# A change to a kernel

A Trainium2 kernel in raw Bass. Each change is traced through the code before it is run; then its result is given, and at the end why.

## The inputs

From the reference program:

~~~python
kernel_name = 'mk_adaln_d1_jaxref_r8_839fc0'
~~~

The reference program's inputs, by name, type and shape:

~~~text
L0_attn_x: float32 [16, 256, 128]
L0_attn_W_in: float32 [512, 128]
L0_attn_W_conv: float32 [256, 4]
L0_attn_b_conv: float32 [256]
L0_attn_W_x: float32 [48, 256]
L0_attn_W_dt: float32 [256, 16]
L0_attn_b_dt: float32 [256]
L0_attn_A_log: float32 [256, 16]
L0_attn_D: float32 [256]
L0_attn_rms_w: float32 [256]
L0_attn_W_out: float32 [128, 256]
L0_ffn_ln1_w: float32 [128]
L0_ffn_ln1_b: float32 [128]
L0_ffn_w_qkv: float32 [128, 384]
L0_ffn_w_proj: float32 [128, 128]
L0_ffn_ln2_w: float32 [128]
L0_ffn_ln2_b: float32 [128]
L0_ffn_gate_w: float32 [128, 8]
L0_ffn_gate_b: float32 [8]
L0_ffn_w1: float32 [8, 128, 512]
L0_ffn_w2: float32 [8, 512, 128]
L0_c: float32 [16, 128]
L0_wmod: float32 [128, 768]
~~~

## The kernel

This version passes the check below. Parts that the changes do not touch are left out, as marked.

~~~python
import concourse.bass as bass
from concourse import mybir
from contextlib import ExitStack
def adaln_block(nc, io, out):
    fp32 = mybir.dt.float32
    bf16 = mybir.dt.bfloat16
    ALU = mybir.AluOpType
    ACT = mybir.ActivationFunctionType
    AX = mybir.AxisListType
    B, D, T = io["x"].shape
    P = 128
    NH = io["w_inT"].shape[1] // P // 2
    NS = io["a_log"].shape[2]
    TAPS = io["w_conv"].shape[2]
    R = io["w_dtT"].shape[0]
    DK = 8
    NHD = D // DK
    HS = NHD // 2
    E = io["gate_w"].shape[1]
    HC = io["w1"].shape[2] // P
    NC = T // P
    U = 4
    NU = NS // U
    ZU = NH * U
    FILLS = NHD
# ... lines 26 to 32 left out
    with ctx:
# ... lines 34 to 36 left out
        S = {}
# ... lines 38 to 57 left out
        gate_w = sb("gate_w", [P, E])
        gate_b = sb("gate_b", [1, E])
        w1 = sb("w1", [P, E, HC * P])
        w2 = sb("w2", [P, E, HC, D])
# ... lines 62 to 68 left out
        mean_d = sb("mean_d", [P, P])
        mean_i = sb("mean_i", [P, P])
        pick = sb("pick", [96, 2 * NS, P], bf16)
        ones_row = sb("ones_row", [1, P])
        eps_ln = sb("eps_ln", [P, 1])
        eps_rms = sb("eps_rms", [P, 1])
# ... lines 75 to 77 left out
        rank_e = sb("rank_e", [P, E])
        x_all = sb("x_all", [P, B, T])
        xf_all = sb("xf_all", [P, B, T])
        mod_p = sb("mod_p", [P, 2])
        pcen = sb("pcen", [P, T])
        psq = sb("psq", [P, T])
        prs = sb("prs", [P, T])
        h1 = sb("h1", [P, T])
        xp = sb("xp", [P, NH, TAPS - 1 + T])
# ... lines 87 to 91 left out
        bc = sb("bc", [96, T], bf16)
# ... lines 93 to 96 left out
        dA = [sb(f"dA{k}", [P, ZU, T]) for k in range(2)]
        H = [sb(f"H{k}", [P, ZU, T]) for k in range(2)]
        mod_q = sb("mod_q", [P, 3])
        y_s = sb("y_s", [P, NH, T])
        qsq = sb("qsq", [P, NH, T])
        qrs = sb("qrs", [P, T])
        qcen = sb("qcen", [P, T])
        x1 = sb("x1", [P, T])
        h2 = sb("h2", [P, T])
        hn = sb("hn", [P, T])
# ... lines 107 to 110 left out
        mx = sb("mx", [P, NC, NHD])
# ... lines 112 to 116 left out
        yn = sb("yn", [P, NC, D])
        ynT = sb("ynT", [P, T])
        x2 = sb("x2", [P, T])
        fcen = sb("fcen", [P, T])
        fsq = sb("fsq", [P, T])
        frs = sb("frs", [P, T])
        def bank(k):
            return ctx.enter_context(nc.psum_tensor(f"bank{k}", [P, 512], fp32))
        pb, ring0, ring1, yb, qb, fb, s0, s1 = [bank(k) for k in range(8)]
# ... lines 126 to 134 left out
        loads = [(x_all, io["x"].rearrange("b d t -> d b t")), (w_inT, io["w_inT"]), (w_conv, io["w_conv"]),
# ... lines 136 to 141 left out
        with nc.Block() as block:
            @block.sync
            def _(sp):
                for tile, src in loads:
                    sp.dma_start(tile[:], src).then_inc(s_load, 16)
                sp.wait_ge(s_load, 16 * len(loads))
            @block.gpsimd
            def _(pool):
                nc.gpsimd.memset(ident[:], 0.0)
                nc.gpsimd.memset(mean_d[:], 1.0 / D)
                nc.gpsimd.memset(mean_i[:], 1.0 / (NH * P))
                nc.gpsimd.memset(pick[:], 0.0)
                nc.gpsimd.memset(ones_row[:], 1.0)
                nc.gpsimd.memset(eps_ln[:], 1e-5)
                nc.gpsimd.memset(eps_rms[:], 1e-6)
# ... lines 157 to 162 left out
                count = 1
                for part in range(3):
# ... lines 165 to 167 left out
                    count += 1
                    pool.wait_ge(s_const, count)
                nc.gpsimd.iota(rank_e[:], pattern=[[-1, E]], base=E, channel_multiplier=0,
                               allow_small_or_imprecise_dtypes=True)
                nc.gpsimd.tensor_copy(ident_b[:], ident[:]).then_inc(s_const, 1)
                assert count + 1 == CONSTS
            @block.scalar
            def _(act):
# ... lines 176 to 180 left out
                nc.scalar.activation(c_tmp[:, 1], c_tmp[:, 0], ACT.Exp, bias=zero[:], scale=-1.0).then_inc(s_silc, 1)
# ... lines 182 to 184 left out
                nc.scalar.activation(c_tmp[:, 1], c_tmp[:, 2], ACT.Exp, bias=zero[:], scale=-1.0).then_inc(s_silc, 1)
            @block.vector
            def _(dve):
                count = 0
                def link(ins):
                    nonlocal count
                    count += 1
                    ins.then_inc(s_mod, 1)
                    dve.wait_ge(s_mod, count)
                dve.wait_ge(s_load, 16 * len(loads))
                link(nc.vector.tensor_scalar(c_tmp[:, 0], cT[:], LEAST, None, ALU.max))
                nc.vector.memset(xp[:, :, 0:TAPS - 1], 0.0)
# ... lines 197 to 201 left out
                link(nc.vector.tensor_tensor(c_tmp[:, 0], cT[:], c_tmp[:, 1], ALU.mult))
                dve.wait_ge(s_setup, 1)
                link(nc.vector.tensor_copy(mods[:], yb[:, 0:6 * B].rearrange("p (m b) -> p m b", b=B)))
                for m in (1, 4):
                    nc.vector.tensor_scalar(mods[:, m], mods[:, m], 1.0, None, ALU.add)
                for k, m in enumerate((2, 5)):
                    link(nc.vector.tensor_scalar(c_tmp[:, 1], mods[:, m], -1.0, None, ALU.mult))
                    link(nc.vector.tensor_tensor(mods_abs[:, k], mods[:, m], c_tmp[:, 1], ALU.max))
                    link(nc.vector.tensor_scalar(mods_abs[:, k], mods_abs[:, k], 0.25, None, ALU.max))
                    link(nc.vector.tensor_scalar(c_tmp[:, 2], mods[:, m], 0.0, 2.0, ALU.is_ge, ALU.mult))
                    link(nc.vector.tensor_scalar(c_tmp[:, 2], c_tmp[:, 2], -1.0, None, ALU.add))
                    link(nc.vector.tensor_tensor(mods[:, m], c_tmp[:, 2], mods_abs[:, k], ALU.mult))
            @block.tensor
            def _(pe):
                pe.wait_ge(s_mod, 2)
                for m in range(6):
                    last = nc.tensor.matmul(yb[:, m * B:(m + 1) * B], w_mod[:, m], c_tmp[:, 0],
                                            start=True, stop=True)
                last.then_inc(s_setup, 1)
        for tag in ("ln1", "rms", "ln2", "at", "mo"):
            for step in ("mean", "cen", "sq", "var", "rs"):
                event(f"{tag}_{step}")
        for name, times in (
                ("h1", 1), ("xz_x", 1), ("xp", 1), ("xz_z", 1), ("z", 1), ("cut", 1), ("sig", 1), ("silu", 1),
                ("dbl", 1), ("bc", 1), ("dtp", 1), ("softp", 1), ("dt", 1), ("u", 1),
                ("zp", NU), ("zv", NU), ("dA", NU), ("Bb", 2 * NU), ("Bused", 2 * NU), ("Cb", 2 * NU),
                ("hc", 2 * NU), ("scan", NU), ("ysum", NU),
                ("yraw", 1), ("yout", 1), ("mix", 1), ("x1", 1), ("h2", 1), ("hn", 1), ("qk", 1), ("hi", 1),
                ("r1", 1), ("mid", 1), ("lo", 1), ("v", 1), ("vc", 1),
                ("smax", FILLS), ("mx", FILLS), ("mxT", 1), ("mxp", 1),
                ("st", FILLS), ("pt", FILLS), ("pv", 1),
                ("yn", 1), ("ynT", 1), ("ynTc", 1), ("proj", 1), ("x2", 1), ("fin", 1),
                ("act_p", 5), ("act_q", 3), ("act_f", 1), ("dve_p", 11), ("dve_q", 3), ("dve_m", 3), ("dve_f", 3)):
# ... lines 235 to 237 left out
        lg = sb("lg", [P, NC, E])
        key = sb("key", [P, NC, E])
        top = sb("top", [P, 2, NC])
        hot = sb("hot", [P, NC, E], bf16)
        xfc = H[0][:, 0]
        xm = dA[0]
        gel = [H[1][:, 2 * k:2 * k + 2] for k in range(4)]
        ot = [y_s[:, k] for k in range(2)]
        banks = [ring0, ring1, s0, s1]
        NP_ = E * HC // 2
        for name, times in (("m_x", 1), ("m_lg", 1), ("m_hot", 1), ("m_mask", E // 2), ("m_xm", E // 2),
                            ("m_up", NP_), ("m_gel", NP_), ("m_y", 1), ("m_out", 1), ("m_chv", 5)):
            event(name, times)
        s_store = ctx.enter_context(nc.semaphore("s_store"))
        def start_counts(sp):
# ... lines 253 to 277 stand in the diff
            return link
        def pipeline(eng, turn):
            turn(-1, False, False, True)
            turn(0, True, False, True)
            with eng.Fori(1, B - 1) as k:
                turn(k, True, True, True)
            turn(B - 1, True, True, False)
            turn(B, False, True, False)
        def token_block(t, k, shift=0):
            return t[:, bass.ds(k + shift, 1), :].rearrange("p a t -> p (a t)")
        def column(t, m, n, k, shift=0):
            return t[:, m:m + n, bass.ds(k + shift, 1)].rearrange("p m a -> p (m a)")
        with nc.Block() as block:
            @block.sync
            def _(sp):
                start_counts(sp)
        ZP = U
        with nc.Block() as block:
# ... lines 296 to 311 stand in the diff
                                    row = 64 * e + slot * DK
                                    sp.dma_start(stack[row:row + DK, qk],
                                                 qk_p[parts[qk]][64 * e:64 * e + DK * HS, qk]).then_inc(s_stack, 16)
                pipeline(sp, turn)
# ... lines 316 to 326 stand in the diff
                                last = nc.gpsimd.tensor_scalar(dA[g % 2][:, z, 1:T], dt_s[:, j, 1:T],
                                                               a_neg[:, j, n:n + 1], -10.0, ALU.mult, ALU.max)
                            last.then_inc(S["zp"], 1)
                pipeline(pool, turn)
            @block.scalar
# ... lines 332 to 395 stand in the diff
                        link_p(nc.scalar.activation(sp_a[:], sp_a[:], ACT.Exp, bias=zero[:], scale=-1.0))
# ... lines 397 to 407 stand in the diff
                pipeline(act, turn)
            @block.vector
            def _(dve):
# ... lines 411 to 449 stand in the diff
                                last = tt(h, h, r, ALU.mult)
                            last.then_inc(S["hc"], 1)
# ... lines 452 to 462 stand in the diff
                        tt(mx_p[:, 2], mx_r[:], mx_p[:, 1], ALU.subtract).then_inc(S["mxp"], 1)
                        link_m.close()
                    if scan:
                        exponents(0)
                        inputs(0)
                        exponents(1)
                    if att:
                        maxima(0, 4)
                    if scan:
                        states(0)
                    if att:
# ... lines 474 to 477 left out
                        exponents(2)
                    if att:
                        maxima(10, 16)
                        scaled_maxima()
                    if scan:
                        inputs(2)
                        states(2)
                        exponents(3)
                        inputs(3)
# ... lines 487 to 503 stand in the diff
                            last = tt(yn[:, c].rearrange("p (h v) -> p h v", v=DK), sums[:, c, :, 0:DK],
# ... lines 505 to 530 stand in the diff
                                if tap == 0:
                                    ins = ts(pz[:, j], src, w_conv[:, j, 0:1], b_conv[:, j:j + 1], ALU.mult, ALU.add)
# ... lines 533 to 558 stand in the diff
                        link_p(nc.vector.tensor_copy(bc[0:64], bc_v[0:64]))
# ... lines 560 to 581 stand in the diff
            @block.tensor
# ... lines 583 to 593 stand in the diff
                    def broadcast(name, g, q, first):
                        for n in range(2):
                            last = mm(ring[q][:, n * T:(n + 1) * T], pick[:, first + g * U + 2 * q + n], bc[:], start=True, stop=True)
# ... lines 597 to 631 stand in the diff
                                last = mm(to, PT[:, h % RD, m, c * P:(c + 1) * P], vA[:, m, h], start=m == 0, stop=m == NC - 1)
                        if h == NHD - 1:
                            last.then_inc(S["pv"], 1)
# ... lines 635 to 641 stand in the diff
                            ins.then_inc(S["st"], 1)
                            if h >= 1:
                                weigh(h - 1)
                        if last == NHD:
                            weigh(NHD - 1)
                    if scan:
# ... lines 648 to 654 stand in the diff
                    if att:
                        scores(4, 10)
                    if scan:
                        broadcast_b(1)
                        sum_states(0)
                        broadcast_c(1)
                    if att:
                        scores(10, 16)
                        transpose_maxima()
                    if scan:
                        broadcast_b(2)
                        sum_states(1)
                        broadcast_c(2)
                    if att:
                        pe.wait_ge(s_mrow, 16 * 6 * k)
                        weighed(0, 8)
                    if scan:
                        broadcast_b(3)
# ... lines 673 to 742 stand in the diff
                pipeline(pe, turn)
        with nc.Block() as block:
# ... lines 745 to 774 stand in the diff
                        last = nc.vector.scalar_tensor_tensor(key[:, c], lg[:, c], top[:, 0, c:c + 1], rank_e[:], ALU.is_equal, ALU.mult)
                    link(last)
                    link(nc.vector.tensor_reduce(top[:, 1], key[:], AX.X, ALU.max))
                    for c in range(NC):
# ... lines 779 to 788 stand in the diff
                    link.close()
# ... lines 790 to 824 stand in the diff
                        last.then_inc(S["m_up"], 1)
                        if f >= 2:
                            down(f - 2)
                    down(NP_ - 2)
                    down(NP_ - 1)
def kernel(**inputs):
    import numpy as np
    import concourse.bacc as bacc
    from concourse import mybir as mb
# ... lines 834 to 844 left out
    D = qkv.shape[0]
    data = {
        "x": a["L0_attn_x"].transpose(0, 2, 1),
        "w_inT": a["L0_attn_W_in"].T,
        "w_conv": halves(a["L0_attn_W_conv"]),
        "b_conv": halves(a["L0_attn_b_conv"]),
        "w_dbl": halves(np.concatenate([bc_cols, bc_cols, bc_cols], axis=1)),
# ... lines 852 to 872 left out
    for name, v in data.items():
        v = np.ascontiguousarray(v)
        arrays[f"in_{name}"] = v
        io[name] = nc.dram_tensor(f"in_{name}", v.shape, mb.dt.from_np(v.dtype), kind="ExternalInput").ap()
# ... lines 877 to 880 left out
~~~

## The check

Each version is built for the chip and then run in the instruction-level simulator with its race detector on. The run must end, and the outputs must be finite and agree with the reference within bounds. A version can fail by a data race, a semaphore race, a deadlock, NaN or inf, wrong values, a read of memory that it has not written, or a refusal by the build. The simulator fills memory that was never written with NaN and refuses most reads of bytes that still belong to an earlier tile.

## Change 1, to the kernel above

~~~diff
--- before.py
+++ after.py
@@ -253,25 +253,24 @@
             for name in per:
                 sp.sem_inc(S[name], 1)
             sp.sem_inc(s_store, 16)
-        def waits(eng, turn, shift=0):
+        def counts(eng, turn, shift=0):
             kept = {}
-            def wait(name, k=1):
+            def count(name, k=1):
                 n = per[name]
                 if isinstance(turn, int):
-                    eng.wait_ge(S[name], (turn + shift) * n + k + 1)
-                    return
+                    return (turn + shift) * n + k + 1
                 if n not in kept:
                     kept[n] = turn if n == 1 else eng.snap(turn * n)
-                eng.wait_ge(S[name], kept[n] + (shift * n + k + 1))
-            return wait
-        def chained(wait, name):
+                return kept[n] + (shift * n + k + 1)
+            return count
+        def chained(eng, at, name):
             count = 0
             def link(ins):
                 nonlocal count
                 count += 1
                 assert count <= per[name]
                 ins.then_inc(S[name], 1)
-                wait(name, count)
+                eng.wait_ge(S[name], at(name, count))
             def close():
                 assert count == per[name], (name, count)
             link.close = close
@@ -296,16 +295,16 @@
             @block.sync
             def _(sp):
                 def turn(k, scan, att, prep):
-                    wa = waits(sp, k, -1)
-                    wq = waits(sp, k)
-                    if att:
-                        wa("mxp")
+                    was = counts(sp, k, -1)
+                    now = counts(sp, k)
+                    if att:
+                        sp.wait_ge(S["mxp"], was("mxp"))
                         for e in range(2):
                             for part in range(3):
                                 row = 64 * e + KR + part
                                 sp.dma_start(stack[row:row + 1, 0], mx_p[e * HS:(e + 1) * HS, part]).then_inc(s_mrow, 16)
                     if scan:
-                        wq("lo")
+                        now("lo")
                         for qk in range(2):
                             for slot, parts in enumerate(SLOTS):
                                 for e in range(2):
@@ -316,11 +315,11 @@
             @block.gpsimd
             def _(pool):
                 def turn(k, scan, att, prep):
-                    wait = waits(pool, k)
-                    if scan:
-                        wait("dt")
+                    now = counts(pool, k)
+                    if scan:
+                        pool.wait_ge(S["dt"], now("dt"))
                         for g in range(NU):
-                            wait("scan", g - 1 if g >= 2 else 0)
+                            pool.wait_ge(S["scan"], now("scan", g - 1 if g >= 2 else 0))
                             nc.gpsimd.tensor_tensor(dA[g % 2][:, :, 0:1], zeros[:], zeros[:], ALU.add)
                             for z in range(ZP):
                                 j, n = z // U, g * U + z % U
@@ -332,64 +331,64 @@
             def _(act):
                 nc.scalar.preload_act_table_set("natural_log_exp_and_others")
                 def turn(k, scan, att, prep):
-                    wait, wa, wp = waits(act, k), waits(act, k, -1), waits(act, k, 1)
+                    now, was, then = counts(act, k), counts(act, k, -1), counts(act, k, 1)
                     two = "p (a t) -> p a t"
-                    def square(w, tag, source, result):
-                        w(f"{tag}_cen")
+                    def square(at, tag, source, result):
+                        act.wait_ge(S[f"{tag}_cen"], at(f"{tag}_cen"))
                         nc.scalar.activation(result, source, ACT.Square, bias=zero[:]).then_inc(S[f"{tag}_sq"], 1)
-                    def inverse_root(w, link, tag, variance, eps, result):
-                        w(f"{tag}_var")
+                    def inverse_root(at, link, tag, variance, eps, result):
+                        act.wait_ge(S[f"{tag}_var"], at(f"{tag}_var"))
                         link(nc.scalar.activation(result, variance, ACT.Ln, bias=eps))
                         nc.scalar.activation(result, result, ACT.Exp, bias=zero[:], scale=-0.5).then_inc(S[f"{tag}_rs"], 1)
                     def weights(first, last):
                         for f in range(first, last):
-                            wa("st", f + 1)
+                            act.wait_ge(S["st"], was("st", f + 1))
                             nc.scalar.activation(PT[:, f % RD], sbank[f % 2][:].rearrange(two, t=T), ACT.Exp,
                                                  bias=zero[:], scale=float(DK) ** -0.5).then_inc(S["pt"], 1)
-                    link_p, link_q, link_f = chained(wp, "act_p"), chained(wait, "act_q"), chained(wa, "act_f")
+                    link_p, link_q, link_f = chained(act, then, "act_p"), chained(act, now, "act_q"), chained(act, was, "act_f")
                     for g in range(NU):
                         if scan:
-                            wait("zp", g + 1)
-                            wait("zv", g + 1)
+                            act.wait_ge(S["zp"], now("zp", g + 1))
+                            act.wait_ge(S["zv"], now("zv", g + 1))
                             nc.scalar.activation(dA[g % 2][:, :, 1:T], dA[g % 2][:, :, 1:T], ACT.Exp,
                                                  bias=zero[:]).then_inc(S["dA"], 1)
                         if att and g >= 2:
                             weights((g - 2) * 8, (g - 1) * 8)
                     if prep:
-                        square(wp, "ln1", pcen[:], psq[:])
-                    if scan:
-                        square(wait, "rms", y_s[:], qsq[:])
-                    if att:
-                        wa("ynT")
+                        square(then, "ln1", pcen[:], psq[:])
+                    if scan:
+                        square(now, "rms", y_s[:], qsq[:])
+                    if att:
+                        act.wait_ge(S["ynT"], was("ynT"))
                         nc.scalar.activation(ynT[:], fb[:, 0:T], ACT.Copy).then_inc(S["ynTc"], 1)
                     if prep:
-                        inverse_root(wp, link_p, "ln1", pb[:, T:2 * T], eps_ln[:], prs[:])
-                    if scan:
-                        inverse_root(wait, link_q, "rms", yb[:, T:2 * T], eps_rms[:], qrs[:])
-                    if prep:
-                        wp("xz_x")
+                        inverse_root(then, link_p, "ln1", pb[:, T:2 * T], eps_ln[:], prs[:])
+                    if scan:
+                        inverse_root(now, link_q, "rms", yb[:, T:2 * T], eps_rms[:], qrs[:])
+                    if prep:
+                        act.wait_ge(S["xz_x"], then("xz_x"))
                         nc.scalar.activation(xp[:, :, TAPS - 1:], pb[:].rearrange(two, t=T), ACT.Copy).then_inc(S["xp"], 1)
                     if att:
-                        square(wa, "mo", fcen[:], fsq[:])
-                    if prep:
-                        wp("xz_z")
+                        square(was, "mo", fcen[:], fsq[:])
+                    if prep:
+                        act.wait_ge(S["xz_z"], then("xz_z"))
                         nc.scalar.activation(pz[:, NH:2 * NH], pb[:].rearrange(two, t=T), ACT.Copy).then_inc(S["z"], 1)
                     if scan:
-                        square(wait, "ln2", qcen[:], qsq[:, 0])
-                    if att:
-                        inverse_root(wa, link_f, "mo", fb[:, T:2 * T], eps_ln[:], frs[:])
+                        square(now, "ln2", qcen[:], qsq[:, 0])
+                    if att:
+                        inverse_root(was, link_f, "mo", fb[:, T:2 * T], eps_ln[:], frs[:])
                         link_f.close()
                     if prep:
-                        wp("cut")
+                        act.wait_ge(S["cut"], then("cut"))
                         link_p(nc.scalar.activation(pm[:], pm[:], ACT.Exp, bias=zero[:], scale=-1.0))
                         link_p(nc.scalar.activation(pm[:], pm[:], ACT.Ln, bias=one[:]))
                         nc.scalar.activation(pm[:], pm[:], ACT.Exp, bias=zero[:], scale=-1.0).then_inc(S["sig"], 1)
                     if scan:
-                        inverse_root(wait, link_q, "ln2", yb[:, T:2 * T], eps_ln[:], qrs[:])
-                        square(wait, "at", qcen[:], qsq[:, 1])
-                        inverse_root(wait, link_q, "at", yb[:, T:2 * T], eps_ln[:], qrs[:])
-                    if prep:
-                        wp("dtp")
+                        inverse_root(now, link_q, "ln2", yb[:, T:2 * T], eps_ln[:], qrs[:])
+                        square(now, "at", qcen[:], qsq[:, 1])
+                        inverse_root(now, link_q, "at", yb[:, T:2 * T], eps_ln[:], qrs[:])
+                    if prep:
+                        act.wait_ge(S["dtp"], then("dtp"))
                         for j in range(NH):
                             last = nc.scalar.activation(sp_a[:, j], pb[:, j * T:(j + 1) * T], ACT.Abs, bias=b_dt[:, j:j + 1])
                         link_p(last)
@@ -397,11 +396,11 @@
                         nc.scalar.activation(sp_a[:], sp_a[:], ACT.Ln, bias=one[:]).then_inc(S["softp"], 1)
                         link_p.close()
                     if scan:
-                        wait("qk")
+                        act.wait_ge(S["qk"], now("qk"))
                         nc.scalar.activation(qk_p[0][:], qb[:].rearrange(two, t=T), ACT.Copy).then_inc(S["hi"], 1)
-                        wait("r1")
+                        act.wait_ge(S["r1"], now("r1"))
                         nc.scalar.activation(qk_p[1][:], qk_r[:], ACT.Copy).then_inc(S["mid"], 1)
-                        wait("v")
+                        act.wait_ge(S["v"], now("v"))
                         nc.scalar.activation(vA[:, :, :, 0:DK], qb[:, 0:NC * D].rearrange("p (c h k) -> p c h k", c=NC, k=DK),
                                              ACT.Copy).then_inc(S["vc"], 1)
                         link_q.close()
@@ -411,39 +410,39 @@
                 tt, ts, stt = nc.vector.tensor_tensor, nc.vector.tensor_scalar, nc.vector.scalar_tensor_tensor
                 Hv = [t[:].rearrange("p (j n) t -> p j n t", j=NH) for t in H]
                 def turn(k, scan, att, prep):
-                    wait, wa, wp = waits(dve, k), waits(dve, k, -1), waits(dve, k, 1)
-                    link_p, link_q = chained(wp, "dve_p"), chained(wait, "dve_q")
-                    link_m, link_f = chained(wa, "dve_m"), chained(wa, "dve_f")
-                    def center(w, tag, source, mean, centered):
-                        w(f"{tag}_mean")
+                    now, was, then = counts(dve, k), counts(dve, k, -1), counts(dve, k, 1)
+                    link_p, link_q = chained(dve, then, "dve_p"), chained(dve, now, "dve_q")
+                    link_m, link_f = chained(dve, was, "dve_m"), chained(dve, was, "dve_f")
+                    def center(at, tag, source, mean, centered):
+                        dve.wait_ge(S[f"{tag}_mean"], at(f"{tag}_mean"))
                         tt(centered, source, mean, ALU.subtract).then_inc(S[f"{tag}_cen"], 1)
-                    def normed(w, link, tag, centered, scale):
-                        w(f"{tag}_rs")
+                    def normed(at, link, tag, centered, scale):
+                        dve.wait_ge(S[f"{tag}_rs"], at(f"{tag}_rs"))
                         link(tt(centered, centered, scale, ALU.mult))
                     def exponents(g):
                         if g >= 2:
-                            wait("scan", g - 1)
+                            dve.wait_ge(S["scan"], now("scan", g - 1))
                         for z in range(ZP, ZU):
                             j, n = z // U, g * U + z % U
                             last = ts(dA[g % 2][:, z, 1:T], dt_s[:, j, 1:T], a_neg[:, j, n:n + 1], -10.0, ALU.mult, ALU.max)
                         last.then_inc(S["zv"], 1)
                     def inputs(g):
-                        wait("ysum", g - 1 if g >= 2 else 0)
+                        dve.wait_ge(S["ysum"], now("ysum", g - 1 if g >= 2 else 0))
                         for q in range(2):
-                            wait("Bb", 2 * g + q + 1)
+                            dve.wait_ge(S["Bb"], now("Bb", 2 * g + q + 1))
                             r = ring[q][:].rearrange("p (n t) -> p n t", t=T)
                             for j in range(NH):
                                 last = tt(Hv[g % 2][:, j, 2 * q:2 * q + 2], u_s[:, j:j + 1].to_broadcast([P, 2, T]), r, ALU.mult)
                             last.then_inc(S["Bused"], 1)
                     def states(g):
-                        wait("Bused", 2 * g + 2)
-                        wait("dA", g + 1)
+                        dve.wait_ge(S["Bused"], now("Bused", 2 * g + 2))
+                        dve.wait_ge(S["dA"], now("dA", g + 1))
                         flat = H[g % 2][:].rearrange("p z t -> p (z t)")
                         nc.vector.tensor_tensor_scan(flat, dA[g % 2][:].rearrange("p z t -> p (z t)"), flat, 0.0,
                                                      ALU.mult, ALU.add).then_inc(S["scan"], 1)
-                        wait("scan", g + 1)
+                        dve.wait_ge(S["scan"], now("scan", g + 1))
                         for q in range(2):
-                            wait("Cb", 2 * g + q + 1)
+                            dve.wait_ge(S["Cb"], now("Cb", 2 * g + q + 1))
                             r = ring[q][:].rearrange("p (n t) -> p n t", t=T)
                             for j in range(NH):
                                 h = Hv[g % 2][:, j, 2 * q:2 * q + 2]
@@ -452,11 +451,11 @@
                     def maxima(first, last):
                         for f in range(first, last):
                             c, e, h = f // 8, f % 2, f // 2 % 4 * 2
-                            wa("smax", f + 1)
+                            dve.wait_ge(S["smax"], was("smax", f + 1))
                             nc.vector.tensor_reduce(mx[:, c, e * HS + h:e * HS + h + 2], sbank[f % 2][:].rearrange("p (g m) -> p g m", m=T),
                                                     AX.X, ALU.max).then_inc(S["mx"], 1)
                     def scaled_maxima():
-                        wa("mxT")
+                        dve.wait_ge(S["mxT"], was("mxT"))
                         link_m(nc.vector.tensor_copy(mx_p[:, 0], qb[0:NHD, 0:T]))
                         link_m(tt(mx_r[:], qb[0:NHD, 0:T], mx_p[:, 0], ALU.subtract))
                         link_m(nc.vector.tensor_copy(mx_p[:, 1], mx_r[:]))
@@ -487,17 +486,17 @@
                         states(3)
                     if prep:
                         link_p(nc.vector.tensor_copy(mod_p[:], column(mods, 0, 2, k, 1)))
-                        center(wp, "ln1", token_block(x_all, k, 1), pb[:, 0:T], pcen[:])
-                    if scan:
-                        wait("ysum", NU)
+                        center(then, "ln1", token_block(x_all, k, 1), pb[:, 0:T], pcen[:])
+                    if scan:
+                        dve.wait_ge(S["ysum"], now("ysum", NU))
                         for j in range(NH):
                             last = stt(y_s[:, j], sil[:, j], skip[:, j:j + 1], yb[:, j * T:(j + 1) * T], ALU.mult, ALU.add)
                         last.then_inc(S["yraw"], 1)
                         link_q(nc.vector.tensor_copy(mod_q[:], column(mods, 2, 3, k)))
-                        wait("yraw")
+                        dve.wait_ge(S["yraw"], now("yraw"))
                         tt(y_s[:], y_s[:], sil[:, NH:], ALU.mult).then_inc(S["rms_cen"], 1)
                     if att:
-                        wa("pv")
+                        dve.wait_ge(S["pv"], was("pv"))
                         sums = fb[:, 0:NC * NHD * V1].rearrange("p (c h v) -> p c h v", c=NC, v=V1)
                         link_f(nc.vector.reciprocal(rden[:], sums[:, :, :, DK]))
                         for c in range(NC):
@@ -505,26 +504,26 @@
                                       rden[:, c].rearrange("p (h a) -> p h a", a=1).to_broadcast([P, NHD, DK]), ALU.mult)
                         last.then_inc(S["yn"], 1)
                     if prep:
-                        normed(wp, link_p, "ln1", pcen[:], prs[:])
+                        normed(then, link_p, "ln1", pcen[:], prs[:])
                         ts(h1[:], pcen[:], mod_p[:, 1:2], mod_p[:, 0:1], ALU.mult, ALU.add).then_inc(S["h1"], 1)
                     if scan:
-                        wait("rms_cen")
-                        wait("rms_rs")
+                        dve.wait_ge(S["rms_cen"], now("rms_cen"))
+                        dve.wait_ge(S["rms_rs"], now("rms_rs"))
                         for j in range(NH):
                             last = stt(y_s[:, j], y_s[:, j], rms_w[:, j:j + 1], qrs[:], ALU.mult, ALU.mult)
                         last.then_inc(S["yout"], 1)
                     if att:
-                        wa("proj")
+                        dve.wait_ge(S["proj"], was("proj"))
                         tt(x2[:], h2[:], fb[:, 0:T], ALU.add).then_inc(S["x2"], 1)
                         link_f(nc.vector.tensor_copy(gb_f[:], column(mods, 5, 1, k, -1)))
                     if scan:
-                        wait("mix")
+                        dve.wait_ge(S["mix"], now("mix"))
                         stt(x1[:], yb[:, 0:T], mod_q[:, 0:1], token_block(x_all, k), ALU.mult, ALU.add).then_inc(S["x1"], 1)
                     if att:
-                        wa("x2")
-                        center(wa, "mo", x2[:], fb[:, 0:T], fcen[:])
-                    if prep:
-                        wp("xp")
+                        dve.wait_ge(S["x2"], was("x2"))
+                        center(was, "mo", x2[:], fb[:, 0:T], fcen[:])
+                    if prep:
+                        dve.wait_ge(S["xp"], then("xp"))
                         for tap in range(TAPS):
                             for j in range(NH):
                                 src = xp[:, j, tap:tap + T]
@@ -533,26 +532,26 @@
                                 else:
                                     ins = stt(pz[:, j], src, w_conv[:, j, tap:tap + 1], pz[:, j], ALU.mult, ALU.add)
                             link_p(ins)
-                        wp("z")
+                        dve.wait_ge(S["z"], then("z"))
                         ts(pm[:], pz[:], LEAST, None, ALU.max).then_inc(S["cut"], 1)
                     if scan:
-                        wait("x1")
-                        center(wait, "ln2", x1[:], yb[:, 0:T], qcen[:])
+                        dve.wait_ge(S["x1"], now("x1"))
+                        center(now, "ln2", x1[:], yb[:, 0:T], qcen[:])
                         nc.vector.tensor_copy(token_block(x_all, k), x1[:])
                     if att:
-                        normed(wa, link_f, "mo", fcen[:], frs[:])
+                        normed(was, link_f, "mo", fcen[:], frs[:])
                         ts(token_block(xf_all, k, -1), fcen[:], ln[:, 2:3], ln[:, 3:4], ALU.mult, ALU.add)
                         stt(token_block(x_all, k, -1), x2[:], gb_f[:], token_block(x_all, k, -1), ALU.mult, ALU.add).then_inc(S["fin"], 1)
                         link_f.close()
                     if scan:
-                        normed(wait, link_q, "ln2", qcen[:], qrs[:])
+                        normed(now, link_q, "ln2", qcen[:], qrs[:])
                         ts(h2[:], qcen[:], mod_q[:, 2:3], mod_q[:, 1:2], ALU.mult, ALU.add).then_inc(S["h2"], 1)
-                        wait("h2")
-                        center(wait, "at", h2[:], yb[:, 0:T], qcen[:])
-                    if prep:
-                        wp("sig")
+                        dve.wait_ge(S["h2"], now("h2"))
+                        center(now, "at", h2[:], yb[:, 0:T], qcen[:])
+                    if prep:
+                        dve.wait_ge(S["sig"], then("sig"))
                         tt(sil[:], pz[:], pm[:], ALU.mult).then_inc(S["silu"], 1)
-                        wp("dbl")
+                        dve.wait_ge(S["dbl"], then("dbl"))
                         nc.vector.tensor_copy(rank_s[:], pb[0:R, T:2 * T])
                         link_p(nc.vector.tensor_copy(bc[:], pb[0:96, 0:T]))
                         link_p(tt(bc_v[0:64], pb[0:64, 0:T], bc[0:64], ALU.subtract))
@@ -560,22 +559,22 @@
                         link_p(tt(bc_v[0:32], bc_v[0:32], bc[0:32], ALU.subtract))
                         nc.vector.tensor_copy(bc[0:32], bc_v[0:32]).then_inc(S["bc"], 1)
                     if scan:
-                        normed(wait, link_q, "at", qcen[:], qrs[:])
+                        normed(now, link_q, "at", qcen[:], qrs[:])
                         ts(hn[:], qcen[:], ln[:, 0:1], ln[:, 1:2], ALU.mult, ALU.add).then_inc(S["hn"], 1)
                     if prep:
-                        wp("softp")
+                        dve.wait_ge(S["softp"], then("softp"))
                         for j in range(NH):
                             last = ts(sp_r[:, j], pb[:, j * T:(j + 1) * T], b_dt[:, j:j + 1], 0.0, ALU.add, ALU.max)
                         link_p(last)
                         stt(dt_s[:], sp_a[:], 1e-4, sp_r[:], ALU.add, ALU.add).then_inc(S["dt"], 1)
-                        wp("dt")
+                        dve.wait_ge(S["dt"], then("dt"))
                         tt(u_s[:], dt_s[:], sil[:, 0:NH], ALU.mult).then_inc(S["u"], 1)
-                        wp("u")
+                        dve.wait_ge(S["u"], then("u"))
                         link_p.close()
                     if scan:
-                        wait("hi")
+                        dve.wait_ge(S["hi"], now("hi"))
                         tt(qk_r[:], qb[:].rearrange("p (a t) -> p a t", t=T), qk_p[0][:], ALU.subtract).then_inc(S["r1"], 1)
-                        wait("mid")
+                        dve.wait_ge(S["mid"], now("mid"))
                         tt(qk_p[2][:], qk_r[:], qk_p[1][:], ALU.subtract).then_inc(S["lo"], 1)
                         link_q.close()
                 pipeline(dve, turn)
@@ -583,11 +582,11 @@
             def _(pe):
                 mm = nc.tensor.matmul
                 def turn(k, scan, att, prep):
-                    wait, wa, wp = waits(pe, k), waits(pe, k, -1), waits(pe, k, 1)
-                    def mean(w, tag, source, to):
+                    now, was, then = counts(pe, k), counts(pe, k, -1), counts(pe, k, 1)
+                    def mean(at, tag, source, to):
                         mm(to[:, 0:T], mean_d[:], source, start=True, stop=True).then_inc(S[f"{tag}_mean"], 1)
-                    def variance(w, tag, source, to, over=mean_d):
-                        w(f"{tag}_sq")
+                    def variance(at, tag, source, to, over=mean_d):
+                        pe.wait_ge(S[f"{tag}_sq"], at(f"{tag}_sq"))
                         for j, s in enumerate(source):
                             last = mm(to[:, T:2 * T], over[:], s, start=j == 0, stop=j == len(source) - 1)
                         last.then_inc(S[f"{tag}_var"], 1)
@@ -597,35 +596,35 @@
                         last.then_inc(S[name], 1)
                     def broadcast_b(g):
                         for q in range(2):
-                            wait("hc", 2 * g - 1 + q if g else 0)
+                            pe.wait_ge(S["hc"], now("hc", 2 * g - 1 + q if g else 0))
                             broadcast("Bb", g, q, 0)
                     def broadcast_c(g):
                         for q in range(2):
-                            wait("Bused", 2 * g + q + 1)
+                            pe.wait_ge(S["Bused"], now("Bused", 2 * g + q + 1))
                             broadcast("Cb", g, q, NS)
                     def sum_states(g):
                         hv = H[g % 2][:].rearrange("p (j n) t -> p n j t", j=NH)
-                        wait("hc", 2 * g + 2)
+                        pe.wait_ge(S["hc"], now("hc", 2 * g + 2))
                         for n in range(U):
                             last = mm(yb[:], ident[:], hv[:, n], start=g == 0 and n == 0, stop=g == NU - 1 and n == U - 1)
                         last.then_inc(S["ysum"], 1)
                     def scores(first, last):
                         for f in range(first, last):
                             c, e, h = f // 8, f % 2, f // 2 % 4 * 2
-                            wa("mx", f - 1 if f >= 2 else 0)
+                            pe.wait_ge(S["mx"], was("mx", f - 1 if f >= 2 else 0))
                             rows = slice(64 * e, 64 * e + KR)
                             for n in range(2):
                                 ins = mm(sbank[f % 2][:, n * T:(n + 1) * T], stack[rows, 0, h + n, c * P:(c + 1) * P],
                                          stack[rows, 1, h + n, :], start=True, stop=True)
                             ins.then_inc(S["smax"], 1)
                     def transpose_maxima():
-                        wa("mx", FILLS)
-                        wa("vc")
+                        pe.wait_ge(S["mx"], was("mx", FILLS))
+                        pe.wait_ge(S["vc"], was("vc"))
                         for c in range(NC):
                             last = nc.tensor.transpose(qb[0:NHD, c * P:(c + 1) * P], mx[:, c], ident[:])
                         last.then_inc(S["mxT"], 1)
                     def weigh(h):
-                        wa("pt", h + 1)
+                        pe.wait_ge(S["pt"], was("pt", h + 1))
                         for c in range(NC):
                             to = fb[:, (c * NHD + h) * V1:(c * NHD + h + 1) * V1]
                             for m in range(NC):
@@ -635,7 +634,7 @@
                     def weighed(first, last):
                         for h in range(first, last):
                             e, n = h % 2, h // 2
-                            wa("pt", h - 1 if h >= 2 else 0)
+                            pe.wait_ge(S["pt"], was("pt", h - 1 if h >= 2 else 0))
                             rows = slice(64 * e, 64 * e + KR + 3)
                             for c in range(NC):
                                 ins = mm(sbank[h % 2][:, c * T:(c + 1) * T], stack[rows, 1, n, c * P:(c + 1) * P], stack[rows, 0, n, :], start=True, stop=True)
@@ -648,7 +647,7 @@
                         broadcast_b(0)
                     if att:
                         pe.wait_ge(s_stack, 16 * 24 * k)
-                        wa("pt", 0)
+                        pe.wait_ge(S["pt"], was("pt", 0))
                         scores(0, 4)
                     if scan:
                         broadcast_c(0)
@@ -673,70 +672,70 @@
                         sum_states(2)
                         broadcast_c(3)
                     if prep:
-                        mean(wp, "ln1", token_block(x_all, k, 1), pb)
+                        mean(then, "ln1", token_block(x_all, k, 1), pb)
                     if att:
                         weighed(8, 16)
                     if scan:
                         sum_states(3)
                     if att:
-                        wa("yn")
+                        pe.wait_ge(S["yn"], was("yn"))
                         for c in range(NC):
                             last = nc.tensor.transpose(fb[:, c * P:(c + 1) * P], yn[:, c], ident[:])
                         last.then_inc(S["ynT"], 1)
                     if prep:
-                        variance(wp, "ln1", [psq[:]], pb)
-                    if scan:
-                        variance(wait, "rms", [qsq[:, j] for j in range(NH)], yb, mean_i)
-                    if att:
-                        wa("ynTc")
+                        variance(then, "ln1", [psq[:]], pb)
+                    if scan:
+                        variance(now, "rms", [qsq[:, j] for j in range(NH)], yb, mean_i)
+                    if att:
+                        pe.wait_ge(S["ynTc"], was("ynTc"))
                         mm(fb[:, 0:T], w_proj[:], ynT[:], start=True, stop=True).then_inc(S["proj"], 1)
                     if prep:
-                        wp("h1")
+                        pe.wait_ge(S["h1"], then("h1"))
                         for j in range(NH):
                             last = mm(pb[:, j * T:(j + 1) * T], w_inT[:, j * P:(j + 1) * P], h1[:], start=True, stop=True)
                         last.then_inc(S["xz_x"], 1)
                     if scan:
-                        wait("yout")
+                        pe.wait_ge(S["yout"], now("yout"))
                         for j in range(NH):
                             last = mm(yb[:, 0:T], w_outT[:, j], y_s[:, j], start=j == 0, stop=j == NH - 1)
                         last.then_inc(S["mix"], 1)
                     if att:
-                        wa("x2")
-                        mean(wa, "mo", x2[:], fb)
-                    if prep:
-                        wp("xp")
+                        pe.wait_ge(S["x2"], was("x2"))
+                        mean(was, "mo", x2[:], fb)
+                    if prep:
+                        pe.wait_ge(S["xp"], then("xp"))
                         for j in range(NH):
                             last = mm(pb[:, j * T:(j + 1) * T], w_inT[:, (NH + j) * P:(NH + j + 1) * P], h1[:], start=True, stop=True)
                         last.then_inc(S["xz_z"], 1)
                     if scan:
-                        wait("x1")
-                        mean(wait, "ln2", x1[:], yb)
-                    if att:
-                        variance(wa, "mo", [fsq[:]], fb)
-                    if scan:
-                        variance(wait, "ln2", [qsq[:, 0]], yb)
-                        wait("h2")
-                        mean(wait, "at", h2[:], yb)
-                    if prep:
-                        wp("silu")
+                        pe.wait_ge(S["x1"], now("x1"))
+                        mean(now, "ln2", x1[:], yb)
+                    if att:
+                        variance(was, "mo", [fsq[:]], fb)
+                    if scan:
+                        variance(now, "ln2", [qsq[:, 0]], yb)
+                        pe.wait_ge(S["h2"], now("h2"))
+                        mean(now, "at", h2[:], yb)
+                    if prep:
+                        pe.wait_ge(S["silu"], then("silu"))
                         for j in range(NH):
                             mm(pb[0:96, 0:T], w_dbl[:, j], sil[:, j], start=j == 0, stop=j == NH - 1)
                         for j in range(NH):
                             last = mm(pb[0:R, T:2 * T], w_rank[:, j], sil[:, j], start=j == 0, stop=j == NH - 1)
                         last.then_inc(S["dbl"], 1)
                     if scan:
-                        variance(wait, "at", [qsq[:, 1]], yb)
-                    if prep:
-                        wp("bc")
+                        variance(now, "at", [qsq[:, 1]], yb)
+                    if prep:
+                        pe.wait_ge(S["bc"], then("bc"))
                         for j in range(NH):
                             last = mm(pb[:, j * T:(j + 1) * T], w_dtT[:, j * P:(j + 1) * P], rank_s[:], start=True, stop=True)
                         last.then_inc(S["dtp"], 1)
                     if scan:
-                        wait("hn")
+                        pe.wait_ge(S["hn"], now("hn"))
                         for n, w in enumerate((w_q, w_k)):
                             last = mm(qb[:, n * T:(n + 1) * T], w[:], hn[:], start=True, stop=True)
                         last.then_inc(S["qk"], 1)
-                        wait("r1")
+                        pe.wait_ge(S["r1"], now("r1"))
                         for c in range(NC):
                             last = mm(qb[:, c * D:(c + 1) * D], hn[:, c * P:(c + 1) * P], w_v[:], start=True, stop=True)
                         last.then_inc(S["v"], 1)
@@ -745,30 +744,30 @@
             @block.sync
             def _(sp):
                 with sp.Fori(0, B) as i:
-                    wait = waits(sp, i)
-                    wait("m_out")
+                    now = counts(sp, i)
+                    sp.wait_ge(S["m_out"], now("m_out"))
                     sp.dma_start(out[bass.ds(i, 1)].rearrange("a d t -> (a d) t"), ot[0]).then_inc(s_store, 16)
                 sp.wait_ge(s_store, 16 * B + 16)
             @block.gpsimd
             def _(pool):
                 with pool.Fori(0, B) as i:
-                    wait = waits(pool, i)
-                    wait("m_xm", 0)
+                    now = counts(pool, i)
+                    pool.wait_ge(S["m_xm"], now("m_xm", 0))
                     nc.gpsimd.tensor_copy(xfc, xf_all[:, bass.ds(i, 1), :].rearrange("p a t -> p (a t)")).then_inc(S["m_x"], 1)
             @block.scalar
             def _(act):
                 with act.Fori(0, B) as i:
-                    wait = waits(act, i)
+                    now = counts(act, i)
                     for f in range(NP_):
-                        wait("m_up", f + 1)
+                        act.wait_ge(S["m_up"], now("m_up", f + 1))
                         nc.scalar.activation(gel[f % 4], banks[f % 4][:].rearrange("p (c t) -> p c t", t=T),
                                              ACT.Gelu_apprx_tanh, bias=zero[:]).then_inc(S["m_gel"], 1)
             @block.vector
             def _(dve):
                 with dve.Fori(0, B) as i:
-                    wait = waits(dve, i)
-                    link = chained(wait, "m_chv")
-                    wait("m_lg")
+                    now = counts(dve, i)
+                    link = chained(dve, now, "m_chv")
+                    dve.wait_ge(S["m_lg"], now("m_lg"))
                     link(nc.vector.tensor_copy(lg[:], fb[:, 0:NC * E].rearrange("p (c e) -> p c e", e=E)))
                     link(nc.vector.tensor_reduce(top[:, 0], lg[:], AX.X, ALU.max))
                     for c in range(NC):
@@ -779,10 +778,10 @@
                         last = nc.vector.tensor_scalar(hot[:, c], key[:, c], top[:, 1, c:c + 1], None, ALU.is_equal)
                     last.then_inc(S["m_hot"], 1)
                     for k in range(E // 2):
-                        wait("m_mask", k + 1)
+                        dve.wait_ge(S["m_mask"], now("m_mask", k + 1))
                         nc.vector.tensor_tensor(xm[:, 2 * k:2 * k + 2], xfc.rearrange("p (a t) -> p a t", a=1).to_broadcast([P, 2, T]),
                                                 sbank[k % 2][:].rearrange("p (e t) -> p e t", t=T), ALU.mult).then_inc(S["m_xm"], 1)
-                    wait("m_y")
+                    dve.wait_ge(S["m_y"], now("m_y"))
                     link(nc.vector.tensor_copy(gb_f[:], column(mods, 5, 1, i)))
                     dve.wait_ge(s_store, i * 16 + 16)
                     nc.vector.scalar_tensor_tensor(ot[0], yb[:, 0:T], gb_f[:], x_all[:, bass.ds(i, 1), :].rearrange("p a t -> p (a t)"), ALU.mult, ALU.add).then_inc(S["m_out"], 1)
@@ -790,35 +789,35 @@
             @block.tensor
             def _(pe):
                 with pe.Fori(0, B) as i:
-                    wait = waits(pe, i)
+                    now = counts(pe, i)
                     mm = nc.tensor.matmul
-                    wait("m_x")
+                    pe.wait_ge(S["m_x"], now("m_x"))
                     for c in range(NC):
                         mm(fb[:, c * E:(c + 1) * E], xfc[:, c * P:(c + 1) * P], gate_w[:], start=True, stop=False)
                         last = mm(fb[:, c * E:(c + 1) * E], ones_row[:], gate_b[:], start=False, stop=True)
                     last.then_inc(S["m_lg"], 1)
-                    wait("m_hot")
-                    wait("m_gel", 0)
+                    pe.wait_ge(S["m_hot"], now("m_hot"))
+                    pe.wait_ge(S["m_gel"], now("m_gel", 0))
                     for k in range(E // 2):
                         if k >= 2:
-                            wait("m_xm", k - 1)
+                            pe.wait_ge(S["m_xm"], now("m_xm", k - 1))
                         for e in range(2):
                             for c in range(NC):
                                 last = mm(sbank[k % 2][:, e * T + c * P:e * T + (c + 1) * P],
                                           hot[:, c, 2 * k + e:2 * k + e + 1].to_broadcast([P, P]), ident_b[:], start=True, stop=True)
                         last.then_inc(S["m_mask"], 1)
-                    wait("m_out", 0)
+                    pe.wait_ge(S["m_out"], now("m_out", 0))
                     def down(f):
-                        wait("m_gel", f + 1)
+                        pe.wait_ge(S["m_gel"], now("m_gel", f + 1))
                         for c in range(2):
                             h = 2 * f + c
                             last = mm(yb[:, 0:T], w2[:, h // HC, h % HC], gel[f % 4][:, c], start=h == 0, stop=h == E * HC - 1)
                         if f == NP_ - 1:
                             last.then_inc(S["m_y"], 1)
-                    wait("m_xm", E // 2)
+                    pe.wait_ge(S["m_xm"], now("m_xm", E // 2))
                     for f in range(NP_):
                         if f >= 4:
-                            wait("m_gel", f - 3)
+                            pe.wait_ge(S["m_gel"], now("m_gel", f - 3))
                         for c in range(2):
                             h = 2 * f + c
                             last = mm(banks[f % 4][:, c * T:(c + 1) * T], w1[:, h // HC, (h % HC) * P:(h % HC + 1) * P], xm[:, h // HC], start=True, stop=True)
~~~

### Trace

1. The hunks, in the diff's order.
 - Helpers: `waits` becomes `counts`, which returns a number and waits on nothing. `chained` takes `eng` and `at`, and calls `eng.wait_ge(S[name], at(name, count))`.
 - Sync turn: `wa("mxp")` becomes `sp.wait_ge(S["mxp"], was("mxp"))`, and `wq("lo")` becomes `now("lo")`. Touches `qk_p`, `mx_p`, `stack`, `s_stack`, `s_mrow`.
 - Gpsimd turn: waits on dt and scan, for `dA`.
 - Scalar turn: all waits rewritten, the `square` and `inverse_root` helpers, three chains.
 - Vector turn: likewise, four chains and the `center` and `normed` helpers.
 - Tensor turn: likewise, around pb, ring, yb, qb, fb and the sbank tiles.
 - Last block, five engines: m_x to m_out and m_chv.
 No buffer, shape or operand changes.

2. Is the arithmetic of the counts the same? For an int turn the old code waited for `(turn + shift) * n + k + 1`, and the new one returns that. For turn -1 with shift 1, n=1, k=1 this is 2: one from `sp.sem_inc(S[name], 1)` in start_counts and one from the event. For a register turn, `kept[n] + (shift * n + k + 1)` is returned, with the same snap on the same engine. In turn 1 with shift -1, n=16, f=0: 16 - 16 + 1 + 1 = 2, as before. This closes.

3. Does `chained` wait on the right engine? `chained(act, then, "act_p")` pairs act with `then = counts(act, k, 1)`. In vector, `chained(dve, was, "dve_m")` and its siblings use dve. In the last block, `chained(dve, now, "m_chv")`. The inner `count` of chained is its own nonlocal, separate from the function inside counts. The increment still precedes the wait, so link n waits for n above the base. Closed by `eng.wait_ge(S[name], at(name, count))`.

4. Does every other former wait survive as a real `wait_ge`? Gpsimd: `pool.wait_ge(S["dt"], now("dt"))` and scan with `g - 1 if g >= 2 else 0`; both present. Scalar: zp, zv, st, ynT, xz_x, xz_z, cut, dtp, qk, r1, v and the helper waits on `_cen` and `_var` are present with matching names and shifts. The parameter called `at` in `square` does not clash with the tag string "at".

5. Vector: scan, ysum, Bb, Bused, dA, Cb, smax, mxT, yraw, pv, rms_cen, rms_rs, proj, mix, x2, xp, z, x1, h2, sig, dbl, softp, dt, u, hi and mid all carry `dve.wait_ge`. Tensor: hc, Bused, mx, vc, pt, yn, ynTc, h1, yout, x2, xp, x1, h2, silu, bc, hn and r1 all carry `pe.wait_ge`; `mean` ignored its waiter before and still does. The last block keeps m_out, m_xm, m_up, m_lg, m_mask, m_y, m_x, m_hot and m_gel.

6. The sync turn. The first wait is genuine: `sp.wait_ge(S["mxp"], was("mxp"))`. The second line is `now("lo")`. Does that wait? `count` contains only returns and possibly `eng.snap(turn * n)`; with n=1 not even a snap. The result is discarded, so no instruction is emitted. The wait on lo has disappeared.

7. What did lo order? The loop that follows issues `sp.dma_start(stack[row:row + DK, qk], qk_p[parts[qk]][...]).then_inc(s_stack, 16)`. The tensor wait `16 * 24 * k` means 24 such copies a turn. They read `qk_p[0]`, written by the scalar engine with `hi`; `qk_p[1]`, written with `mid`; and `qk_p[2]`, written by the vector engine with `lo`. The chain qk, hi, r1, mid, lo ends in `tt(qk_p[2][:], qk_r[:], qk_p[1][:], ALU.subtract).then_inc(S["lo"], 1)`. SP's wait for lo covered all three.

8. Turn -1 has scan False and att False: SP does nothing. Turn 0 has scan True and att False: no mxp wait either. SP thus issues 24 DMAs as the block opens, while the other engines are still in turn -1. The writes of qk_p come at the end of turn 0, after four scan groups and three norms. Does anything make scalar's `hi` write wait for those DMAs? Its wait is `act.wait_ge(S["qk"], now("qk"))`, and qk comes from tensor's matmuls on hn. In turn 0 tensor has att False and does not wait on s_stack. So the DMA read and the activation write of `qk_p[0]` have no ordering edge in either direction. The same holds for parts 1 and 2.

9. A middle trip, turn 1. SP waits for mxp of this turn (value 1 - 1 + 1 + 1 = 2), issues six row DMAs on s_mrow, then the 24 copies at once. Tensor afterwards runs `weighed(0, 8)` and `weighed(8, 16)`, which read `stack[rows, 1, n, ...]` and `stack[rows, 0, n, :]`. In the old code lo of turn 1 came after those reads. Now SP writes stack rows while they are read: a second unordered pair, also putting the wrong turn's data in place. The last scan turn, B-1, is the same; turn B has scan False.

10. Could a semaphore race come first? Turn 1's copies follow mxp, which follows maxima, which follow tensor's pass of `pe.wait_ge(s_stack, 16 * 24 * k)` at 384. So turn 1's wait for turn 0's copies is not met by turn 1's increments. No separate semaphore race appears. Nor does a hang: lo is still incremented, s_stack still reaches its count, and fewer waits cannot block.

11. Could NaN or an unwritten read come first? The turn 0 DMAs read qk_p before its printed writers. Whether a left-out line fills qk_p is not visible. If it is unfilled, NaN is copied into stack, but tensor consumes it only in turn 1's scores, whereas the conflicting write of `qk_p[0]` happens in turn 0. The Trainium skill's DMA page says that the completion semaphore is the ordering a kernel author has, and the scalar write waits on none of these.

12. Forecast: one deliberate-looking rewrite drops a wait, `now("lo")`. The unordered pair on qk_p in turn 0 exists on every schedule and is met before any computed NaN or wrong output. An objection to the unwritten read itself is the rival; the race ranks first.

Verdict before the run: it fails with a data race (chance of passing: 2 in 100).

### Result

The version read memory that it had not written, or went out of bounds.

~~~text
RuntimeError: Attempt to read data for sbuf tensor qk_p0 (id: 75) accessed memory that's uninitialized
~~~

## Trying a fix

Steps 6 and 11 found this fault. The message names `qk_p0`, the tile that step 11 says turn 0's copies may read unfilled, because the bare `now("lo")` of step 6 emits no wait. A repair can supply SP's wait on `lo`, which covers all three parts.

~~~diff
--- before.py
+++ after.py
@@ -305,5 +305,5 @@
                                 sp.dma_start(stack[row:row + 1, 0], mx_p[e * HS:(e + 1) * HS, part]).then_inc(s_mrow, 16)
                     if scan:
-                        now("lo")
+                        sp.wait_ge(S["lo"], now("lo"))
                         for qk in range(2):
                             for slot, parts in enumerate(SLOTS):
~~~

SP again holds turn k's 24 copies until `lo` reaches k + 2, after the `hi`, `mid` and `lo` writes of that turn, so `qk_p` is filled and the reads of `stack` by `weighed` are past. The count equals the one of the version that passed, and no other printed call of `now`, `was` or `then` stands without a `wait_ge`. The remaining risk is a slip elsewhere in the rewrite that the early stop hid. Chance of passing: 96 in 100.

The patched version passed the check.

The run confirms the cause and the repair: the wait on `lo` cures the fault and puts back the order the kernel had before the change, no more. It gives up nothing of the split into counts and waits. The other hunks passed only together, so none is proven alone; the patched version was not run on a chip.

## Why change 1 failed

The deciding rule comes from the check: a DMA's read of SBUF that was never written is refused at the read itself, whether or not its data is used later. Before the change, the waiting call on `lo` protected the copies, because that count comes after the writes of all three parts.

A chip would be harmed too: the DMA would take whatever the bytes hold into `stack`, later used by the scores. The Trainium skill's DMA page says that semaphore waits happen on the issuing sequencer before dispatch, and in turn 0 none is left before these copies.

The trace in hindsight. Steps 6 to 9 hold: they found the dropped wait and its effect. Step 11 went wrong: "If it is unfilled, NaN is copied into stack, but tensor consumes it only in turn 1's scores". It weighed the unwritten read by when its NaN would be consumed, though the check counts such a read as a failure in itself. Step 12 then ranked the race first, although that needs the later activation write to meet the earlier DMA read. Step 8 already held the answer: the copies issue "as the block opens", and the write comes at the end of turn 0, so the read is met first.

The unordered pair of step 8 and the overwriting of `stack` in step 9 follow from the code, but the run stopped before it could show either. The patched version has neither, since its wait on `lo` orders them.

To carry over. When a helper that waited is changed to one that only returns a count, check that the count of every former call now reaches a `wait_ge` on the engine that waited before. Where a DMA that reads SBUF loses its wait, ask first whether its first read can now precede the first write, since the check refuses that read at once, before any race with the later writer.
